# A change to a kernel

A Trainium2 kernel in raw Bass for eight cores. Each change is traced through the code before it is run; then its result is given, and at the end why.

## The inputs

From the reference program:

~~~python
kernel_name = 'mk_prb_d1_jaxref_1024_c22093'
def setup_inputs(seed: int = 0):
    np.random.seed(seed)
    _w = jnp.asarray
    def _L0_attn_setup():
        import jax, jax.numpy as jnp
        import numpy as np
        BSZ, T, DM, N = (8, 4096, 1024, 64)
        LN_EPS = 1e-05
        key = jax.random.key(seed)
        ks = jax.random.split(key, 7)
        return {'x': jax.random.normal(ks[0], (BSZ, T, DM), jnp.float32), 'log_A': jax.random.normal(ks[1], (DM, N), jnp.float32) * 0.01 - 4.0, 'B_param': jax.random.normal(ks[2], (DM, N), jnp.float32) * 0.01, 'C_param': jax.random.normal(ks[3], (DM, N), jnp.float32) * 0.01, 'D_param': jnp.ones((DM,), jnp.float32), 'log_dt': jax.random.normal(ks[4], (DM,), jnp.float32) * 0.01 - 4.0, 'ln_gamma': jnp.ones((DM,), jnp.float32), 'ln_beta': jnp.zeros((DM,), jnp.float32), 'W_out': jax.random.normal(ks[5], (DM, DM), jnp.float32) / np.sqrt(DM).astype(np.float32), 'b_out': jnp.zeros((DM,), jnp.float32)}
    _L0_attn_in = _L0_attn_setup()
    def _L0_ffn_setup():
        import jax, jax.numpy as jnp
        import numpy as np
        EMB = 1024
        FF = 4 * EMB
        def _ternary(w):
            scale = jnp.maximum(jnp.mean(jnp.abs(w)), 1e-08)
            w_t = jnp.clip(jnp.round(w / scale), -1.0, 1.0)
            return w + jax.lax.stop_gradient(w_t - w)
        key = jax.random.key(seed)
        kx, k1, k2, kb1, kb2 = jax.random.split(key, 5)
        x = jax.random.normal(kx, (4, 2048, EMB), dtype=jnp.float32)
        lim1 = 1.0 / np.sqrt(EMB)
        lim2 = 1.0 / np.sqrt(FF)
        W1 = jax.random.uniform(k1, (FF, EMB), jnp.float32, -lim1, lim1)
        b1 = jax.random.uniform(kb1, (FF,), jnp.float32, -lim1, lim1)
        W2 = jax.random.uniform(k2, (EMB, FF), jnp.float32, -lim2, lim2)
        b2 = jax.random.uniform(kb2, (EMB,), jnp.float32, -lim2, lim2)
        return {'x': x, 'W1': W1, 'b1': b1, 'W2': W2, 'b2': b2}
    _L0_ffn_in = _L0_ffn_setup()
    _d = {
        "L0_attn_x": _L0_attn_in["x"],
        "L0_attn_log_A": _L0_attn_in["log_A"],
        "L0_attn_B_param": _L0_attn_in["B_param"],
        "L0_attn_C_param": _L0_attn_in["C_param"],
        "L0_attn_D_param": _L0_attn_in["D_param"],
        "L0_attn_log_dt": _L0_attn_in["log_dt"],
        "L0_attn_ln_gamma": _L0_attn_in["ln_gamma"],
        "L0_attn_ln_beta": _L0_attn_in["ln_beta"],
        "L0_attn_W_out": _L0_attn_in["W_out"],
        "L0_attn_b_out": _L0_attn_in["b_out"],
        "L0_ffn_W1": _L0_ffn_in["W1"],
        "L0_ffn_b1": _L0_ffn_in["b1"],
        "L0_ffn_W2": _L0_ffn_in["W2"],
        "L0_ffn_b2": _L0_ffn_in["b2"],
    }
    _x0 = _d["L0_attn_x"]
    _d["L0_attn_x"] = jax.random.normal(jax.random.fold_in(jax.random.key(seed), 1), (8, 2048, 1024), dtype=_x0.dtype)
    del _x0
    return _d
~~~

## The kernel

This version passes the check below. Parts that the changes do not touch are left out, as marked.

~~~python
import math
import numpy as np
from contextlib import ExitStack
import concourse.bass as bass
import concourse.mybir as mybir
from concourse.bass_utils import run_bass_kernel_spmd
F32 = mybir.dt.float32
BF16 = mybir.dt.bfloat16
FP8 = mybir.dt.float8e4
U8 = mybir.dt.uint8
U32 = mybir.dt.uint32
AF = mybir.ActivationFunctionType
ALU = mybir.AluOpType
AX = mybir.AxisListType
T, D, NS, L, M, FF = 2048, 1024, 64, 128, 16, 4096
NU = 4
KX = 5
NKX = KX + 1
PAIRS = [(k, j) for k in range(NKX) for j in range(k + 1)]
NR = len(PAIRS)
NV = NR + NKX + 1
RW = 64
LAM0 = math.exp(-8.0)
TSn = 2048.0
EPS = 1e-5
NB, BT, NF, NP = 4, 512, 32, 16
ONE8, MINUS8 = 56.0, 184.0
NRES = 7
W1_ORDER = [7, 8, 9, 0, 10, 11, 1, 12, 13, 2, 14, 3, 4, 15, 5, 6]
W1_RANK = {p: i for i, p in enumerate(W1_ORDER)}
STREAM_SLOT = {7: 2, 8: 1, 9: 0, 10: 2, 11: 1, 12: 0, 13: 1, 14: 0, 15: 0}
STREAM_PREV = {10: 7, 11: 8, 12: 9, 13: 11, 14: 12, 15: 14}
STREAM_USE = {p: sum(1 for q in STREAM_SLOT if q < p and STREAM_SLOT[q] == STREAM_SLOT[p])
              for p in STREAM_SLOT}
NMR = 2 * NKX
CW = (NKX + 1) * NMR
RWID = 3 * 512 + 3 * 128
K_ORDER = [0, 1, NU] + list(range(2, NU))
BC_ORDER = [NU] + list(range(NU))
CUTS = [slice(0, 512), slice(512, 1024)]
RES_ORDER = [0, 1, 2, 3] + [e for q in range(2, M // 2) for e in (2 * q + 1, 2 * q)]
PRODUCTS = ["m1", "m5", "m2", "m6", "m3", "m4", "m7"]
NQ = M // 2
N_TOT2 = 74
W2_ORDER = list(range(3, NP)) + [0, 1, 2]
def _host_constants():
# ... lines 47 to 71 left out
    cC = np.zeros((128, CW))
    for hf in range(2):
        for k in range(NKX):
            cC[64 * hf:64 * hf + 64, k * NMR + 2 * k + hf] = 1.0
    cC[0:NMR, NKX * NMR:] = np.eye(NMR)
    cS = np.zeros((2 * NU, 2 * NU * 128))
    for r in range(2 * NU):
        cS[r, r * 128:(r + 1) * 128] = 1.0
    c["cS"] = cS.astype(np.float32)
    c["cC"] = cC.astype(np.float32)
    c["cID"] = np.eye(128, dtype=np.float32)
    return c
def build_nc():
    nc = bass.Bass("TRN2", target_bir_lowering=False)
    def din(name, shape):
        return nc.dram_tensor(name, shape, F32, kind="ExternalInput")
# ... lines 88 to 95 left out
    b2 = din("b2", [D])
    cP_in = din("cP", [128, (NU + 1) * 128])
    cQ_in = din("cQ", [128, M * NR])
    cWE_in = din("cWE", [NV, M * 128])
    cC_in = din("cC", [128, CW])
    cS_in = din("cS", [2 * NU, 2 * NU * 128])
    cID_in = din("cID", [128, 128])
    out_t = nc.dram_tensor("out", [T, D], F32, kind="ExternalOutput")
    scr_yw = nc.dram_tensor("scr_yw", [T, D], F32)
    cur = [16512]
    def place(size):
        at = cur[0]
        cur[0] = at + (size + 31) // 32 * 32
        assert cur[0] <= 229344, cur[0]
        return at
    def at(name, cols, dt, offset):
        return nc.alloc_sbuf_tensor_at(name, [128, cols], dt, offset=offset)
    a_W1Q = place(32768)
    a_W2Q = place(32768)
    a_H0 = place(32768)
    a_H1 = place(32768)
# ... lines 117 to 123 left out
    w1qw = w1q8[:, :].bitcast(U32)
    w2q8 = at("w2q8", NF * 1024, FP8, a_W2Q)
    w2qu = w2q8[:, :].bitcast(U8)
    w2qw = w2q8[:, :].bitcast(U32)
# ... lines 128 to 130 left out
    res1 = [at(f"res1_{i}", 2048, F32, a_W1Q + 8192 * (i + 1)) for i in range(3)]
    kr = [at(f"kr{i}", 2048, F32, a_W2Q + 8192 * i) for i in range(4)]
    rw = [at("rwA", 2048, F32, a_W1Q), at("rwB", 2048, F32, a_XT + 24576),
          at("rwC", 2048, F32, a_XT + 16384)]
    g2 = [at(f"g2_{i}", 2048, F32, (a_H2 if i < 4 else a_H1) + 8192 * (i % 4))
          for i in range(8)]
    p2 = [at("p2_0", 2048, F32, a_XT), at("p2_1", 2048, F32, a_R),
          at("p2_2", 2048, F32, a_XT + 8192)]
    u = [[at(f"u{i}_{k}", D, BF16, a_H0 + 10240 * i + 2048 * k) for k in range(NU + 1)]
         for i in range(2)]
    xn = [at(f"xn{i}", D, BF16, a_H0 + 20480 + 2048 * i) for i in range(4)]
    yT = [at(f"yT{i}", D, BF16, a_H0 + 28672 + 2048 * i) for i in range(2)]
    woT = at("woT", 8 * 1024, BF16, a_H1)
    gm = [at(f"gm{k}", D, BF16, a_H1 + 16384 + 2048 * k) for k in range(NU + 1)]
    VTs = [at(f"VTs{i}", 512, BF16, a_H1 + 26624 + 1024 * i) for i in range(2)]
    Va = [at(f"Va{i}", 8 * RW, BF16, a_H1 + 28672 + 1024 * i) for i in range(2)]
    S = at("S", 8 * NR, F32, a_H1 + 30720)
    mst = at("mst", 8 * NR, F32, a_H1 + 31392)
    cQs = [at(f"cQsb{i}", NR, BF16, a_H1 + 32064 + 64 * i) for i in range(2)]
    gx = [at(f"gx{i}", 1024, F32, a_H2 + 4096 * i) for i in range(4)]
    yws = [at(f"yws{i}", D, F32, a_H2 + 16384 + 4096 * i) for i in range(2)]
    PF = at("PF", (NU + 1) * 128, F32, a_H2 + 28672)
    wv = [at("wv0", M * 128, BF16, a_H2 + 24576), at("wv1", M * 128, BF16, a_R)]
    PP = [at(f"PP{i}", (NU + 1) * 128, BF16, a_R + 4096 + 1280 * i) for i in range(2)]
    cQ = at("cQs", M * NR, F32, a_R + 6656)
    lA = at("lA_s", 512, F32, a_W2Q)
    lBC = at("lBC_s", 1024, F32, a_W2Q + 2048)
    lB, lC = lBC[:, 0:512], lBC[:, 512:1024]
    dte = at("dte", 512, F32, a_W2Q + 6144)
    lG = at("lG", 512, F32, a_W2Q + 8192)
    mrow = at("mrow", 512, F32, a_W2Q + 10240)
    rD = at("rD", 512, BF16, a_XT + 4096)
    selb = at("selb", 256, BF16, a_XT + 5120)
    wk = [at(f"wk{k}", 512, F32, a_W2Q + 12288 + 2048 * k) for k in range(NKX)]
    sel8 = at("sel8", 2 * NU * 128, BF16, a_W2Q + 24576)
    mrg = at("mrg", 512, BF16, a_W2Q + 26624)
    gh = at("gh", 512, F32, a_XT + 2048)
    rows = at("rows", RWID, F32, a_XT + 6144)
    cC = at("cCs", CW, F32, a_XT + 14336)
    slot_at = [a_R, a_R + 4096, a_H0, a_H0 + 4096]
    xr = [at(f"xr{i}", D, F32, slot_at[i]) for i in range(4)]
    bo_bc = at("bo_bc", D, F32, a_MB)
    b2_bc = at("b2_bc", D, F32, a_R)
    bs = [at("bs0", 16 * 512, FP8, a_XT + 16384), at("bs1", 16 * 512, FP8, a_XT),
          at("bs2", 16 * 512, FP8, a_XT + 8192)]
    fold = [at(f"fold{i}", 512, F32, a_XT + 28672 + 2048 * i) for i in range(2)]
    as_ = [at("as0", 16 * 128, BF16, a_R), at("as1", 16 * 128, BF16, a_R + 4096),
           at("as2", 16 * 128, BF16, a_XT + 24576)]
    w2h = w2q8.ap().rearrange("p (i j n d) -> p j n i d", i=16, j=2, n=2, d=512)
    h0t = h[0].ap().rearrange("p (k i j t) -> p k j i t", k=4, i=16, j=2, t=128)
    def h_block(e, f):
        b, tk = e // 4, e % 4
        if b == 0:
            return h[0][:, tk * 4096 + f * 128:tk * 4096 + (f + 1) * 128]
        return h[b][:, f * BT + tk * 128:f * BT + (tk + 1) * 128]
    def h_half(e, j):
        b, tk = e // 4, e % 4
        if b == 0:
            return h0t[:, tk, j, :, :]
        return h[b].ap().rearrange("p (i j k t) -> p k j i t", i=16, j=2, k=4, t=128)[:, tk, j, :, :]
    def halves_of(t_, width):
        return t_.ap().rearrange("p (i d) -> p i d", d=width)
    def a_sum_at(q):
        if q == 0:
            return [halves_of(t_, 128) for t_ in as_]
        return [halves_of(as_[2], 128), h_half(1, 0), h_half(1, 1)]
    def slot_of(e):
        return e % 4
    def slot_use(e):
        return e // 4 + 1
# ... lines 201 to 204 left out
    def small(name, cols, dt=F32):
        return at(name, cols, dt, place(cols * (2 if dt == BF16 else 4)))
    cst = small("cst", 4)
    bns = small("bns", M * 12)
# ... lines 209 to 228 left out
    pX = nc.alloc_psum_tensor("pX", [128, 1024], F32)
    pQ = nc.alloc_psum_tensor("pQ", [128, 1024], F32)
    pY = nc.alloc_psum_tensor("pY", [128, 1024], F32)
    pW = nc.alloc_psum_tensor("pW", [128, 1024], F32)
    ptile = [pQ, pY, pW, pX]
    pA = [t_[:, hf * 512:(hf + 1) * 512] for t_ in ptile for hf in range(2)]
    pO = [pX if i == M - 1 else pW for i in range(M)]
    xbank = [pX[:, 0:512].bitcast(BF16), pX[:, 512:1024].bitcast(BF16)]
    vbank = pQ[:, 512:1024].bitcast(BF16)
    st = ExitStack()
    def sem(name):
        return st.enter_context(nc.semaphore(name))
    def quad_banks(q):
        t0, t1 = (pW, pX) if q % 2 == 1 else (pQ, pY)
        return {"a": t0[:, 0:512], "b": t0[:, 512:1024],
                "c": t1[:, 0:512], "d": t1[:, 512:1024]}
    def products_done(q, name):
        return 7 * q + PRODUCTS.index(name) + 1
    def bc_row(t, off, n=128, width=D):
        return bass.AP(t, off, [[0, n], [1, width]])
    with st:
# ... lines 250 to 252 left out
        d_abc = sem("d_abc")
# ... lines 254 to 276 left out
        d_sel = sem("d_sel")
        s_mrg = sem("s_mrg")
        s_bc = sem("s_bc")
        s_gm = sem("s_gm")
        s_mrow = sem("s_mrow")
        s_mev = sem("s_mev")
# ... lines 283 to 320 left out
        with nc.Block() as blk:
            @blk.sync
            def _(sy):
                sy.dma_start(rows[0:2, :], rows_in.ap()).then_inc(d_rows, 16)
                sy.dma_start(lA[:, :], abc_in.ap()[:, 0:512]).then_inc(d_lA, 16)
                sy.dma_start(lBC[:, :], abc_in.ap()[:, 512:1536]).then_inc(d_abc, 16)
                sy.wait_ge(d_lA, 16)
                for c in range(4):
                    sy.dma_start(gx[c][:, :],
                                 x_in.ap()[c * 128:(c + 1) * 128, :]).then_inc(d_x[c], 16)
                def load_x(c):
                    sy.wait_ge(s_xn, c - 3)
                    sy.dma_start(gx[c % 4][:, :],
                                 x_in.ap()[c * 128:(c + 1) * 128, :]).then_inc(d_xl[c % 4], 16)
                def load_w1_sum(p):
                    src = w1_in.ap()[p, :, :]
                    if p < 3:
                        sy.dma_start(res1[p][:, :], src).then_inc(d_res1[p], 16)
                    elif p < NRES:
                        if p == 3:
                            sy.wait_ge(s_mom, 1)
                            sy.wait_ge(s_bc, NU + 1)
                        sy.dma_start(kr[p - 3][:, :], src).then_inc(d_kr[p - 3], 16)
                    else:
                        sl = STREAM_SLOT[p]
                        if p in STREAM_PREV:
                            sy.wait_ge(s_ab1, W1_RANK[STREAM_PREV[p]] + 1)
                        sy.dma_start(rw[sl][:, :], src).then_inc(d_rw[sl], 16)
                load_x(4)
                load_x(5)
# ... lines 351 to 355 left out
                def load_w1_again(n):
# ... lines 357 to 365 left out
                    elif n < 8:
                        sy.wait_ge(s_wout, M)
                    else:
                        sy.wait_ge(s_q1, NRES + 1)
                    sy.dma_start(g2[n % 8][:, :],
                                 w1_in.ap()[NRES + n, :, :]).then_inc(d_g2[n % 8], 16)
                def load_w2_sum(i):
                    if i < 4:
                        sy.wait_ge(s_q1, 3 + i + 1)
                    else:
                        sy.wait_ge(s_ab2, i - 3)
                    sy.dma_start(kr[i % 4][:, :],
                                 w2_in.ap()[W2_ORDER[i], :, :]).then_inc(d_kr[i % 4], 16)
                def load_w2(n):
                    if n == 0:
                        sy.wait_ge(s_mm1, NF)
                    elif n == 1:
                        sy.wait_ge(s_ssm, M)
                    elif n == 2:
                        sy.wait_ge(s_mm1, 2 * NF)
                    else:
                        sy.wait_ge(s_q2, n + 1)
                    sy.dma_start(p2[n % 3][:, :], w2_in.ap()[3 + n, :, :]).then_inc(d_p2[n % 3], 16)
# ... lines 389 to 399 left out
                def load_xr(e):
                    i = slot_of(e)
                    sy.dma_start(xr[i][:, :],
                                 x_in.ap()[e * 128:(e + 1) * 128, :]).then_inc(d_xy[i], 16)
                def store(e):
                    i = slot_of(e)
                    sy.dma_start(out_t.ap()[e * 128:(e + 1) * 128, :],
                                 xr[i][:, :]).then_inc(d_out[i], 16)
                def wait_store(e):
                    sy.wait_ge(d_out[slot_of(e)], 16 * slot_use(e))
# ... lines 410 to 420 left out
                    sy.wait_ge(s_ep, 4 * q + 4)
                    store(2 * q)
                    if q + 2 < NQ:
                        wait_store(2 * q + 1)
                        load_xr(2 * q + 5)
                        wait_store(2 * q)
                        load_xr(2 * q + 4)
                sl = slice((M - 2) * 128, (M - 1) * 128)
                i = slot_of(M - 2)
                sy.wait_ge(s_ep, 4 * NQ - 3)
                sy.dma_start(out_t.ap()[sl, 512:1024], xr[i][:, 512:1024]).then_inc(d_out[i], 16)
                sy.wait_ge(s_ep, 4 * NQ - 1)
                store(M - 1)
                sy.wait_ge(s_ep, 4 * NQ)
                sy.dma_start(out_t.ap()[sl, 0:512], xr[i][:, 0:512]).then_inc(d_out[i], 16)
                for e in range(M - 4, M):
                    sy.wait_ge(d_out[slot_of(e)],
                               16 * (slot_use(e) + (1 if e == M - 2 else 0)))
            @blk.gpsimd
            def _(gp):
                gp.memset(wv[0][:, :], 0.0)
                gp.memset(wv[1][:, :], 0.0)
                gp.memset(Va[0][:, :], 0.0)
                gp.memset(Va[1][:, :], 0.0).then_inc(s_zero, 1)
                gp.dma_start(cID[:, :], cID_in.ap()).then_inc(d_cid, 16)
                gp.dma_start(sel8[0:2 * NU, :], cS_in.ap()).then_inc(d_sel, 16)
                gp.dma_start(cQ[:, :], cQ_in.ap()).then_inc(d_tab, 16)
                gp.dma_start(PF[:, :], cP_in.ap()).then_inc(d_tab, 16)
                gp.wait_ge(s_zero, 1)
                gp.dma_start(wv[0][0:NV, :], cWE_in.ap()).then_inc(d_we, 16)
                gp.dma_start(wv[1][RW:RW + NV, :], cWE_in.ap()).then_inc(d_we, 16)
                gp.wait_ge(d_x[1], 16)
                for q in range(4):
                    gp.dma_start(woT[:, q * 2048:(q + 1) * 2048],
                                 wo_in.ap()[q, :, :]).then_inc(d_wo[q // 2], 16)
                def store_yw(i):
                    gp.wait_ge(s_yWev, i + 1)
                    gp.dma_start(scr_yw.ap()[i * 128:(i + 1) * 128, :],
                                 yws[i % 2][:, :]).then_inc(d_yw[i % 2], 16)
                for i in range(M):
                    store_yw(i)
                for i in range(2):
                    gp.wait_ge(d_yw[i], 16 * 8)
                def add_projection(e):
                    i = slot_of(e)
                    gp.wait_ge(s_xs, RES_ORDER.index(e) + 1)
                    gp.dma_start(xr[i][:, :], scr_yw.ap()[e * 128:(e + 1) * 128, :],
                                 accum_op=ALU.add).then_inc(d_acc[i], 16)
                for q in range(NQ):
                    add_projection(RES_ORDER[2 * q])
                    add_projection(RES_ORDER[2 * q + 1])
            @blk.scalar
            def _(ac):
                ac.dma_start(gh[0:2 * NU, :], bass.AP(rows_in, 512, [[0, NU], [RWID, 2], [1, 512]])
                             ).then_inc(d_gh, 16)
                ac.dma_start(cC[:, :], cC_in.ap()).then_inc(d_cC, 16)
                ac.dma_start(par[:, :], par_in.ap()).then_inc(d_par, 16)
                ac.wait_ge(s_cst, 1)
                ac.activation(dump[:, 0:1], cst[:, 0:1], AF.Exp)
                ac.wait_ge(d_lA, 16)
                ac.activation(lA[:, :], lA[:, :], AF.Exp).then_inc(s_exp, 1)
                ac.wait_ge(s_row, 1)
                ac.activation(dte[:, :], pY[:, 0:512], AF.Exp).then_inc(s_exp, 1)
                ac.activation(dump[:, 1:2], cst[:, 0:1], AF.Sqrt, bias=cst[:, 2:3])
                mv3 = mv.ap().rearrange("p (c two) -> p c two", two=2)
                def gm_evict(i):
                    k = BC_ORDER[i]
                    ac.wait_ge(s_bc, i + 1)
                    ps = pW if i % 2 == 0 else pY
                    ac.activation(gm[k][:, :], ps[:, :], AF.Copy, bias=0.0,
                                  scale=1.0).then_inc(s_gm, 1)
                def sqrt1(g):
                    ac.wait_ge(s_var, g + 1)
                    ac.activation(sd.ap().unsqueeze(2)[:, 2 * g:2 * g + 2, :],
                                  mv3[:, 2 * g:2 * g + 2, 1:2], AF.Sqrt,
                                  bias=cst[:, 2:3]).then_inc(s_sq1, 1)
                def sqrt2(g):
                    ac.wait_ge(s_rs, g + 1)
                    ac.activation(sd2[:, 2 * g:2 * g + 2], y2[:, 2 * g:2 * g + 2], AF.Sqrt,
                                  bias=cst[:, 2:3]).then_inc(s_sq2, 1)
                def normalise(c):
                    ac.wait_ge(s_rs, c // 2 + 1)
                    if c >= 4:
                        ac.wait_ge(s_Q, c - 3)
                    ac.activation(xn[c % 4][:, :], gx[c % 4][:, :], AF.Identity,
                                  bias=sb[:, c:c + 1],
                                  scale=rstd[:, c:c + 1]).then_inc(s_xn, 1)
                def xT_evict(c):
                    ac.wait_ge(s_T, c + 1)
                    if c == 8:
                        ac.wait_ge(s_ab1, W1_RANK[10] + 1)
                    if c == 12:
                        ac.wait_ge(s_ab1, W1_RANK[13] + 1)
                    ac.activation(xT[:, c * 1024:(c + 1) * 1024], xbank[c % 2],
                                  AF.Copy, bias=0.0, scale=1.0).then_inc(s_xTev, 1)
                def VT_evict(c):
                    ac.wait_ge(s_vtr, c + 1)
                    if c >= 2:
                        ac.wait_ge(s_ssm, c - 1)
                    ac.activation(VTs[c % 2][:, :], vbank[:, 0:512], AF.Copy,
                                  bias=0.0, scale=1.0).then_inc(s_vt, 1)
                def abs1(n):
                    p = W1_ORDER[n]
                    if p >= NRES:
                        sl = STREAM_SLOT[p]
                        ac.wait_ge(d_rw[sl], 16 * (STREAM_USE[p] + 1))
                        src = dst = rw[sl]
                    else:
                        if p < 3:
                            ac.wait_ge(d_res1[p], 16)
                            src = res1[p]
                        else:
                            ac.wait_ge(d_kr[p - 3], 16)
                            src = kr[p - 3]
                        ac.wait_ge(s_ab1, n)
                        dst = junk
                    ac.activation(dst[:, :], src[:, :], AF.Abs,
                                  accum_out=ab1[:, n:n + 1]).then_inc(s_ab1, 1)
                def yT_evict(i):
                    ac.wait_ge(s_ssm, i + 1)
                    if i >= 2:
                        ac.wait_ge(s_wout, i - 1)
                    ac.activation(yT[i % 2][:, :], pY[:, :], AF.Copy,
                                  bias=0.0, scale=1.0).then_inc(s_yTev, 1)
                def yW_evict(i):
                    ac.wait_ge(s_wout, i + 1)
                    if i >= 2:
                        ac.wait_ge(d_yw[i % 2], 16 * (i // 2))
                    ac.activation(yws[i % 2][:, :], pO[i][:, :], AF.Copy,
                                  bias=0.0, scale=1.0).then_inc(s_yWev, 1)
                gm_evict(0)
                ac.wait_ge(s_mrg, 1)
                ac.activation(mrow[0:NMR, :], pQ[0:NMR, 512:1024], AF.Copy, bias=0.0,
                              scale=1.0).then_inc(s_mev, 1)
                gm_evict(1)
                sqrt1(0)
                gm_evict(2)
                normalise(0)
                gm_evict(3)
                gm_evict(4)
                sqrt2(0)
                normalise(1)
                xT_evict(0)
                VT_evict(0)
                xT_evict(1)
                yT_evict(0)
                VT_evict(1)
                sqrt1(1)
                normalise(2)
                sqrt2(1)
                normalise(3)
                yT_evict(1)
                xT_evict(2)
                VT_evict(2)
                xT_evict(3)
                abs1(0)
                yW_evict(0)
                sqrt1(2)
                normalise(4)
                sqrt2(2)
                for c in range(2, M):
                    yT_evict(c)
# ... lines 583 to 598 left out
                def gelu(b, f):
                    n = b * NF + f
                    ac.wait_ge(s_mm1, n + 1)
                    if b == 0:
                        dst = h0t[:, :, f % 2, f // 2, :]
                        src = pA[n % 8].rearrange("p (k t) -> p k t", k=4)
                    else:
                        dst = h[b][:, f * BT:(f + 1) * BT]
                        src = pA[n % 8]
                    ac.activation(dst, src, AF.Gelu,
                                  bias=b1s[:, f:f + 1]).then_inc(s_gelu, 1)
                def abs2(i):
                    ac.wait_ge(d_kr[i % 4], 16 * (i // 4 + 2))
                    if i < 13:
                        dst = kr[i % 4]
                    else:
                        ac.wait_ge(s_ab2, i)
                        dst = junk
                    ac.activation(dst[:, :], kr[i % 4][:, :], AF.Abs,
                                  accum_out=ab2[:, i:i + 1]).then_inc(s_ab2, 1)
                done = 0
# ... lines 620 to 625 left out
                def copy_partial(q, i, name, bank):
                    ac.wait_ge(s_mm2, products_done(q, name))
                    ac.activation(fold[i][:, :], quad_banks(q)[bank], AF.Copy, bias=0.0,
                                  scale=1.0).then_inc(s_copy, 1)
                def scale_residual(e):
                    i = slot_of(e)
                    ac.wait_ge(d_xy[i], 16 * slot_use(e))
                    ac.activation(xr[i][:, :], xr[i][:, :], AF.Identity, bias=sb[:, e:e + 1],
                                  scale=sa[:, e:e + 1]).then_inc(s_xs, 1)
                for q in range(NQ):
                    if q == 1:
# ... lines 637 to 649 left out
            def _(dv):
# ... lines 651 to 656 left out
                mv3 = mv.ap().rearrange("p (c two) -> p c two", two=2)
                def stats(c):
                    if c < 4:
                        dv.wait_ge(d_x[c], 16)
                    else:
                        dv.wait_ge(d_xl[c % 4], 16 * (c // 4))
                    dv.bn_stats(bns[:, c * 12:c * 12 + 6], gx[c % 4][:, 0:512])
                    dv.bn_stats(bns[:, c * 12 + 6:c * 12 + 12], gx[c % 4][:, 512:1024])
                def aggregate(g):
                    dv.bn_aggr(mv[:, 4 * g:4 * g + 2], bns[:, 24 * g:24 * g + 12])
                    dv.bn_aggr(mv[:, 4 * g + 2:4 * g + 4],
                               bns[:, 24 * g + 12:24 * g + 24]).then_inc(s_var, 1)
                def stats_pair(g):
                    stats(2 * g)
                    stats(2 * g + 1)
                    dv.drain()
                    aggregate(g)
                def finish_pair(g):
                    cs = slice(2 * g, 2 * g + 2)
                    dv.wait_ge(s_sq1, g + 1)
                    dv.reciprocal(rstd[:, cs], sd[:, cs])
                    dv.drain()
                    dv.tensor_tensor(vt1.ap().unsqueeze(2)[:, cs, :], mv3[:, cs, 1:2],
                                     rstd.ap().unsqueeze(2)[:, cs, :], ALU.mult)
                    dv.scalar_tensor_tensor(sb.ap().unsqueeze(2)[:, cs, :], mv3[:, cs, 0:1], -1.0,
                                            rstd.ap().unsqueeze(2)[:, cs, :],
                                            ALU.mult, ALU.mult)
                    dv.drain()
                    dv.tensor_tensor(y2[:, cs], vt1[:, cs], rstd[:, cs],
                                     ALU.mult).then_inc(s_rs, 1)
                    dv.tensor_scalar(sa[:, cs], rstd[:, cs], 1.0, None, ALU.add)
                def finish_pair2(g):
                    cs = slice(2 * g, 2 * g + 2)
                    dv.wait_ge(s_sq2, g + 1)
                    dv.reciprocal(rstd2[:, cs], sd2[:, cs])
                    dv.drain()
                def power(k):
                    dv.tensor_tensor(wk[k][:, :], wk[k - 1][:, :], lG[:, :],
                                     ALU.mult).then_inc(s_w, 1)
                dv.wait_ge(d_rows, 16)
                dv.tensor_tensor(rD[0:2, :], rows[0:2, 512:1024], rows[0:2, 1024:1536], ALU.mult)
                dv.tensor_copy(selb[0:2, :], rows[0:2, 1664:1920]).then_inc(s_rD, 1)
                dv.wait_ge(s_exp, 2)
                dv.tensor_tensor(lA[:, :], lA[:, :], dte[:, :], ALU.mult)
                dv.wait_ge(d_abc, 16)
                dv.tensor_tensor(lB, lB, dte[:, :], ALU.mult)
                dv.drain()
                dv.tensor_tensor(wk[0][:, :], lC, lB, ALU.mult).then_inc(s_w, 1)
                dv.tensor_scalar(lG[:, :], lA[:, :], LAM0, -TSn, ALU.subtract, ALU.mult)
                dv.drain()
                power(1)
                dv.drain()
                power(2)
                dv.drain()
                power(3)
                stats(0)
                dv.drain()
                power(4)
                stats(1)
                dv.drain()
                power(5)
                aggregate(0)
                dv.wait_ge(s_mrow, 1)
                dv.wait_ge(d_gh, 16)
                dv.tensor_tensor(mrg[0:2 * NU, :], pQ[0:2 * NU, 512:1024], gh[0:2 * NU, :],
                                 ALU.mult).then_inc(s_mrg, 1)
                finish_pair(0)
                v3 = [Va[i].ap().rearrange("p (b r) -> p b r", r=RW) for i in range(2)]
                m3 = mst.ap().rearrange("p (b r) -> p b r", r=NR)
                S3 = S.ap().rearrange("p (b r) -> p b r", r=NR)
                q3 = pQ[:, 0:8 * NR].rearrange("p (b r) -> p b r", r=NR)
                def make_u(c):
                    dv.wait_ge(s_xn, c + 1)
                    if c >= 2:
                        dv.wait_ge(s_ssm, c - 1)
                    for k in K_ORDER:
                        if c == 0:
                            dv.wait_ge(s_gm, BC_ORDER.index(k) + 1)
                        dv.tensor_tensor(u[c % 2][k][:, :], xn[c % 4][:, :], gm[k][:, :], ALU.mult)
                    if c == 0:
                        finish_pair2(0)
                        dv.wait_ge(d_tab, 32)
                    dv.tensor_scalar(cQs[c % 2][:, :], cQ[:, c * NR:(c + 1) * NR],
                                     rstd2[:, c:c + 1], None, ALU.mult)
                    dv.tensor_scalar(PP[c % 2][:, :], PF[:, :], rstd2[:, c:c + 1], None,
                                     ALU.mult).then_inc(s_u, 1)
                def make_V(c):
                    dv.wait_ge(s_Q, c)
                    if c == 1:
                        dv.tensor_copy(S3[:, :, :], q3).then_inc(s_S, 1)
                    else:
                        dv.tensor_tensor(S3[:, :, :], S3[:, :, :], q3, ALU.add).then_inc(s_S, 1)
                    dv.drain()
                    if c >= 2:
                        dv.wait_ge(s_vtr, c - 1)
                    dv.tensor_tensor(v3[c % 2][:, :, 0:NR], S3[:, :, :], m3[:, :, :],
                                     ALU.mult).then_inc(s_vm, 1)
                mom = pQ[:, 0:8 * NKX].rearrange("p (k b) -> p k b", b=8)
                dv.wait_ge(s_mom, 1)
                dv.wait_ge(d_par, 16)
                dv.wait_ge(s_zero, 1)
                for i in range(2):
                    dv.tensor_tensor(
                        v3[i][:, :, NR:NR + NKX],
                        mom.rearrange("p k b -> p b k"),
                        bet8.unsqueeze(2).to_broadcast([128, 8, NKX]), ALU.mult)
                    dv.tensor_tensor(v3[i][:, :, NR + NKX:NR + NKX + 1],
                                     D8.unsqueeze(2), bet8.unsqueeze(2), ALU.mult)
                for k in range(NKX):
                    r0 = k * (k + 1) // 2
                    inst = dv.tensor_tensor(
                        m3[:, :, r0:r0 + k + 1],
                        mom[:, k, :].unsqueeze(2).to_broadcast([128, 8, k + 1]),
                        gam8.unsqueeze(2).to_broadcast([128, 8, k + 1]), ALU.mult)
                inst.then_inc(s_vm, 1)
                make_u(0)
                make_u(1)
                make_V(1)
                stats(2)
                stats(3)
                dv.drain()
                aggregate(1)
                finish_pair(1)
                finish_pair2(1)
# ... lines 781 to 784 left out
                for c in range(2, M):
# ... lines 786 to 794 left out
                    if c % 2 == 1 and c // 2 + 2 < 8:
                        finish_pair2(c // 2 + 2)
                def set_threshold(src, o):
                    dv.tensor_scalar(thr[:, o:o + 1], src, 1.0 / (FF * D), 1e-8,
                                     ALU.mult, ALU.max)
                    dv.drain()
                    dv.tensor_scalar(thr[:, o + 1:o + 2], thr[:, o:o + 1], 0.5, None, ALU.mult)
                    dv.tensor_scalar(thr[:, o + 2:o + 3], thr[:, o:o + 1], -0.5, None, ALU.mult)
                    dv.drain()
                def quant(src, dst8, dstw, p, o, done):
                    cs = slice(p * 2048, (p + 1) * 2048)
                    ws = slice(p * 512, (p + 1) * 512)
                    dv.tensor_scalar(mb[p % 2][:, :], src[:, :], thr[:, o + 2:o + 3], MINUS8,
                                     ALU.is_lt, ALU.mult)
                    dv.tensor_scalar(dst8[:, cs], src[:, :], thr[:, o + 1:o + 2], ONE8,
                                     ALU.is_gt, ALU.mult)
                    dv.drain()
                    dv.tensor_tensor(dstw[:, ws], dstw[:, ws], mbw[p % 2],
                                     ALU.bitwise_or).then_inc(done, 1)
# ... lines 814 to 833 left out
                for p in range(NP):
# ... lines 835 to 840 left out
                    quant(src, w2qu, w2qw, p, 4, s_q2)
                def b_sum(dst, in0, in1, op, part, parts):
                    c = 16 // parts
                    cs = slice(part * c, (part + 1) * c)
                    return dv.tensor_tensor(dst[:, cs, :], in0[:, cs, :], in1[:, cs, :], op, saturate=False)
                bs3 = [halves_of(bs[i], 512) for i in range(3)]
                def prep(e):
                    i = slot_of(e)
                    dv.wait_ge(d_acc[i], 16 * slot_use(e))
                    dv.tensor_tensor(xr[i][:, :], xr[i][:, :], bo_bc[:, :], ALU.add)
                def a_sum_1(q):
                    dv.tensor_tensor(a_sum_at(q)[0], h_half(2 * q, 0), h_half(2 * q + 1, 1),
                                     ALU.add).then_inc(s_as, 1)
                def a_sum_2(q):
                    dv.tensor_tensor(a_sum_at(q)[1], h_half(2 * q, 0), h_half(2 * q, 1),
                                     ALU.add).then_inc(s_as, 1)
                def a_sum_3(q):
                    dv.tensor_tensor(a_sum_at(q)[2], h_half(2 * q + 1, 0), h_half(2 * q + 1, 1),
                                     ALU.add).then_inc(s_as, 1)
                def a_differences(q):
                    dv.tensor_tensor(h_half(2 * q + 1, 0), h_half(2 * q + 1, 0),
                                     h_half(2 * q, 0), ALU.subtract).then_inc(s_as, 1)
                    dv.tensor_tensor(h_half(2 * q, 1), h_half(2 * q, 1),
                                     h_half(2 * q + 1, 1), ALU.subtract).then_inc(s_as, 1)
# ... lines 865 to 926 left out
            def _(te):
                def bc_pair(ps, k):
                    for hf in range(2):
                        r = 2 * k + hf
                        inst = te.matmul(ps[:, hf * 512:(hf + 1) * 512],
                                         sel8[0:2 * NU, r * 128:(r + 1) * 128], mrg[0:2 * NU, :],
                                         start=True, stop=True)
                    inst.then_inc(s_bc, 1)
                def transpose_x(c):
                    te.wait_ge(s_xn, c + 1)
                    if c >= 2:
                        te.wait_ge(s_xTev, c - 1)
                    for b in range(8):
                        inst = te.transpose(xbank[c % 2][:, b * 128:(b + 1) * 128],
                                            xn[c % 4][:, b * 128:(b + 1) * 128], cID[:, :])
                    inst.then_inc(s_T, 1)
                def chunk_Q(c):
                    te.wait_ge(s_u, c + 1)
                    if c >= 1:
                        te.wait_ge(s_S, c)
                    for b in range(8):
                        inst = te.matmul(pQ[:, b * NR:(b + 1) * NR],
                                         xn[c % 4][:, b * 128:(b + 1) * 128], cQs[c % 2][:, :],
                                         start=True, stop=True)
                    inst.then_inc(s_Q, 1)
                def transpose_V(c):
                    te.wait_ge(s_vm, c + 1)
                    if c >= 1:
                        te.wait_ge(s_vt, c)
                    for i in range(4):
                        inst = te.transpose(vbank[:, i * 128:(i + 1) * 128],
                                            Va[c % 2][:, i * 128:(i + 1) * 128], cID[:, :])
                    inst.then_inc(s_vtr, 1)
                def ssm_local(c):
                    te.wait_ge(s_u, c + 1)
                    if c >= 1:
                        te.wait_ge(s_yTev, c)
                    for hb in range(2):
                        for k in K_ORDER:
                            for b in range(4 * hb, 4 * hb + 4):
                                bs = slice(b * 128, (b + 1) * 128)
                                te.matmul(pY[:, bs], u[c % 2][k][:, bs],
                                          PP[c % 2][:, k * 128:(k + 1) * 128],
                                          start=(k == 0 and b == 4 * hb), stop=False)
                def ssm_state(c):
                    te.wait_ge(s_vt, c + 1)
                    for b in range(8):
                        inst = te.matmul(pY[:, b * 128:(b + 1) * 128],
                                         VTs[c % 2][:, (b // 2) * 128:(b // 2 + 1) * 128],
                                         wv[b % 2][:, c * 128:(c + 1) * 128],
                                         start=False, stop=(b % 4 == 3))
                    inst.then_inc(s_ssm, 1)
                def wout(i):
                    te.wait_ge(s_yTev, i + 1)
                    if i == M - 1:
                        te.wait_ge(s_xTev, M)
                    elif i >= 1:
                        te.wait_ge(s_yWev, i)
                    for hf in range(2):
                        if i == 0:
                            te.wait_ge(d_wo[hf], 32)
                        for b in range(8):
                            q = hf * 4096 + b * 512
                            inst = te.matmul(pO[i][:, hf * 512:(hf + 1) * 512],
                                             yT[i % 2][:, b * 128:(b + 1) * 128],
                                             woT[:, q:q + 512],
                                             start=(b == 0), stop=(b == 7))
                    inst.then_inc(s_wout, 1)
                te.wait_ge(d_rows, 16)
                te.matmul(pY[:, 0:512], rows[0:2, 1536:1664], rows[0:2, 0:512],
                          start=True, stop=True).then_inc(s_row, 1)
                te.wait_ge(s_rD, 1)
                for hf in range(2):
                    inst = te.matmul(pW[:, hf * 512:(hf + 1) * 512],
                                     selb[0:2, hf * 128:(hf + 1) * 128], rD[0:2, :],
                                     start=True, stop=True)
                inst.then_inc(s_bc, 1)
                def moment(k):
                    te.wait_ge(s_w, k + 1)
                    inst = te.matmul(pQ[0:NMR, 512:1024], cC[:, k * NMR:(k + 1) * NMR],
                                     wk[k][:, :], start=(k == 0), stop=(k == NKX - 1))
                    if k == NKX - 1:
                        inst.then_inc(s_mrow, 1)
                def moment_columns():
                    te.wait_ge(s_mev, 1)
                    mom = pQ[:, 0:8 * NKX].rearrange("p (k h j) -> p j k h", h=2, j=4)
                    for j in range(4):
                        inst = te.matmul(mom[:, j, :, :], mrow[0:NMR, j * 128:(j + 1) * 128],
                                         cC[0:NMR, NKX * NMR:CW], start=True, stop=True)
                    inst.then_inc(s_mom, 1)
                te.wait_ge(d_cC, 16)
                for k in range(NKX):
                    moment(k)
                te.wait_ge(s_exp, 2)
                te.wait_ge(d_sel, 16)
                te.wait_ge(s_mrg, 1)
                bc_pair(pY, 0)
                te.wait_ge(s_gm, 1)
                bc_pair(pW, 1)
                moment_columns()
                te.wait_ge(s_gm, 2)
                bc_pair(pY, 2)
                te.wait_ge(s_gm, 3)
                bc_pair(pW, 3)
                te.wait_ge(d_cid, 16)
                transpose_x(0)
                transpose_V(0)
                transpose_x(1)
                chunk_Q(0)
                te.wait_ge(s_gm, NU + 1)
                te.wait_ge(d_we, 32)
                ssm_local(0)
                ssm_state(0)
                transpose_V(1)
                chunk_Q(1)
                ssm_local(1)
                ssm_state(1)
                transpose_x(2)
                transpose_V(2)
                transpose_x(3)
                wout(0)
                for c in range(2, M):
                    if c + 1 < M:
                        chunk_Q(c)
# ... lines 1051 to 1058 left out
                te.wait_ge(s_tot1, 1)
                te.matmul(pQ[:, 0:1], onesf[:, :], tot[:, 0:1],
                          start=True, stop=True).then_inc(s_sc, 1)
                wout(M - 1)
                def mm1(b, f):
# ... lines 1064 to 1076 left out
                    if n == N_TOT2:
                        te.wait_ge(s_gelu, n - 3)
                        te.wait_ge(s_tot2, 1)
                        te.matmul(pA[(n + 4) % 8][:, 0:1], onesf[:, :], tot[:, 1:2],
                                  start=True, stop=True).then_inc(s_sc, 1)
                    if n == N_TOT2 + 4:
                        te.wait_ge(s_thr2, 1)
                    x3 = xT[:, b * 4096:(b + 1) * 4096].rearrange("p (c k t) -> p k c t", c=4, k=8)
                    for k in range(8):
                        inst = te.matmul(pA[n % 8],
                                         w1q8[:, f * 1024 + k * 128:f * 1024 + (k + 1) * 128],
                                         x3[:, k, :, :], start=(k == 0), stop=(k == 7))
                    inst.then_inc(s_mm1, 1)
                def product(ps, a, b, onto=False):
                    for i in range(16):
                        inst = te.matmul(ps, a[:, i, :], b[:, i, :],
                                         start=(i == 0 and not onto), stop=(i == 15),
                                         skip_group_check=onto)
                    inst.then_inc(s_mm2, 1)
                def quad(q):
                    bank = quad_banks(q)
# ... lines 1098 to 1102 left out
                    elif q == 1:
                        te.wait_ge(s_gelu, NB * NF)
                    else:
                        te.wait_ge(s_ep, 4 * (q - 1))
                    if q == 0:
# ... lines 1108 to 1137 left out
    def halves(a):
        return a.reshape(2, 512, NS).transpose(0, 2, 1).reshape(128, 512)
    def cols(a):
        return a.reshape(8, 128).T
# ... lines 1142 to 1176 left out
~~~

## The check

Each version is built for the chip and then run in the instruction-level simulator with its race detector on. The run must end, and the outputs must be finite and agree with the reference within bounds. A version can fail by a data race, a semaphore race, a deadlock, NaN or inf, wrong values, a read of memory that it has not written, or a refusal by the build. The simulator fills memory that was never written with NaN and refuses most reads of bytes that still belong to an earlier tile.

## Change 1, to the kernel above

~~~diff
--- before.py
+++ after.py
@@ -158,7 +158,7 @@
     lB, lC = lBC[:, 0:512], lBC[:, 512:1024]
     dte = at("dte", 512, F32, a_W2Q + 6144)
     lG = at("lG", 512, F32, a_W2Q + 8192)
-    mrow = at("mrow", 512, F32, a_W2Q + 10240)
+    mrow = [at("mrow0", 512, F32, a_W2Q + 10240), at("mrow1", 512, F32, a_W2Q + 27648)]
     rD = at("rD", 512, BF16, a_XT + 4096)
     selb = at("selb", 256, BF16, a_XT + 5120)
     wk = [at(f"wk{k}", 512, F32, a_W2Q + 12288 + 2048 * k) for k in range(NKX)]
@@ -442,8 +442,9 @@
                 gp.memset(wv[1][:, :], 0.0)
                 gp.memset(Va[0][:, :], 0.0)
                 gp.memset(Va[1][:, :], 0.0).then_inc(s_zero, 1)
+                gp.dma_start(sel8[0:2 * NU, :], cS_in.ap()).then_inc(d_sel, 16)
+                gp.wait_ge(d_abc, 16)
                 gp.dma_start(cID[:, :], cID_in.ap()).then_inc(d_cid, 16)
-                gp.dma_start(sel8[0:2 * NU, :], cS_in.ap()).then_inc(d_sel, 16)
                 gp.dma_start(cQ[:, :], cQ_in.ap()).then_inc(d_tab, 16)
                 gp.dma_start(PF[:, :], cP_in.ap()).then_inc(d_tab, 16)
                 gp.wait_ge(s_zero, 1)
@@ -489,6 +490,13 @@
                     ps = pW if i % 2 == 0 else pY
                     ac.activation(gm[k][:, :], ps[:, :], AF.Copy, bias=0.0,
                                   scale=1.0).then_inc(s_gm, 1)
+                def moment_row(i):
+                    ac.wait_ge(s_mrow, i + 1)
+                    if i == 0:
+                        ac.wait_ge(s_mrg, 1)
+                    src = pQ[0:NMR, 512:1024] if i == 0 else pX[0:NMR, 0:512]
+                    ac.activation(mrow[i][0:NMR, :], src, AF.Copy, bias=0.0,
+                                  scale=1.0).then_inc(s_mev, 1)
                 def sqrt1(g):
                     ac.wait_ge(s_var, g + 1)
                     ac.activation(sd.ap().unsqueeze(2)[:, 2 * g:2 * g + 2, :],
@@ -549,12 +557,11 @@
                     ac.activation(yws[i % 2][:, :], pO[i][:, :], AF.Copy,
                                   bias=0.0, scale=1.0).then_inc(s_yWev, 1)
                 gm_evict(0)
-                ac.wait_ge(s_mrg, 1)
-                ac.activation(mrow[0:NMR, :], pQ[0:NMR, 512:1024], AF.Copy, bias=0.0,
-                              scale=1.0).then_inc(s_mev, 1)
+                moment_row(0)
                 gm_evict(1)
                 sqrt1(0)
                 gm_evict(2)
+                moment_row(1)
                 normalise(0)
                 gm_evict(3)
                 gm_evict(4)
@@ -709,17 +716,18 @@
                 power(2)
                 dv.drain()
                 power(3)
-                stats(0)
                 dv.drain()
                 power(4)
-                stats(1)
                 dv.drain()
                 power(5)
-                aggregate(0)
+                stats(0)
                 dv.wait_ge(s_mrow, 1)
                 dv.wait_ge(d_gh, 16)
                 dv.tensor_tensor(mrg[0:2 * NU, :], pQ[0:2 * NU, 512:1024], gh[0:2 * NU, :],
                                  ALU.mult).then_inc(s_mrg, 1)
+                stats(1)
+                dv.drain()
+                aggregate(0)
                 finish_pair(0)
                 v3 = [Va[i].ap().rearrange("p (b r) -> p b r", r=RW) for i in range(2)]
                 m3 = mst.ap().rearrange("p (b r) -> p b r", r=NR)
@@ -1003,19 +1011,23 @@
                 inst.then_inc(s_bc, 1)
                 def moment(k):
                     te.wait_ge(s_w, k + 1)
-                    inst = te.matmul(pQ[0:NMR, 512:1024], cC[:, k * NMR:(k + 1) * NMR],
-                                     wk[k][:, :], start=(k == 0), stop=(k == NKX - 1))
-                    if k == NKX - 1:
+                    dst = pQ[0:NMR, 512:1024] if k < NU else pX[0:NMR, 0:512]
+                    inst = te.matmul(dst, cC[:, k * NMR:(k + 1) * NMR], wk[k][:, :],
+                                     start=(k in (0, NU)), stop=(k in (NU - 1, NKX - 1)))
+                    if k in (NU - 1, NKX - 1):
                         inst.then_inc(s_mrow, 1)
                 def moment_columns():
-                    te.wait_ge(s_mev, 1)
+                    te.wait_ge(s_mev, 2)
                     mom = pQ[:, 0:8 * NKX].rearrange("p (k h j) -> p j k h", h=2, j=4)
                     for j in range(4):
-                        inst = te.matmul(mom[:, j, :, :], mrow[0:NMR, j * 128:(j + 1) * 128],
-                                         cC[0:NMR, NKX * NMR:CW], start=True, stop=True)
+                        for i in range(2):
+                            inst = te.matmul(mom[:, j, :, :],
+                                             mrow[i][0:NMR, j * 128:(j + 1) * 128],
+                                             cC[0:NMR, NKX * NMR:CW], start=(i == 0),
+                                             stop=(i == 1))
                     inst.then_inc(s_mom, 1)
                 te.wait_ge(d_cC, 16)
-                for k in range(NKX):
+                for k in range(NKX - 1):
                     moment(k)
                 te.wait_ge(s_exp, 2)
                 te.wait_ge(d_sel, 16)
@@ -1023,6 +1035,7 @@
                 bc_pair(pY, 0)
                 te.wait_ge(s_gm, 1)
                 bc_pair(pW, 1)
+                moment(NKX - 1)
                 moment_columns()
                 te.wait_ge(s_gm, 2)
                 bc_pair(pY, 2)
~~~

### Trace

1. Hunks, in diff order.
- Allocation: `mrow` becomes two [128, 512] F32 tensors, at `a_W2Q + 10240` and `a_W2Q + 27648`.
- gpsimd: the `sel8` DMA moves ahead of `cID`; a `d_abc` wait is added between them.
- scalar: `moment_row(i)` is added; it waits `s_mrow` (and `s_mrg` for i = 0), reads pQ's upper or pX's lower bank, writes `mrow[i]` and raises `s_mev`.
- scalar order: `moment_row(0)` replaces the old copy; `moment_row(1)` follows `gm_evict(2)`.
- vector: `stats(0)` moves after `power(5)`; `stats(1)`, a drain and `aggregate(0)` move after the `mrg` product.
- tensor: moments 0..3 go to pQ and 4..5 to pX; `s_mrow` rises twice; `moment_columns` waits `s_mev` 2 and adds two matmuls per j; `moment(5)` moves after `bc_pair(pW, 1)`.

2. Does `mrow1` overlap anything live? It spans 27648..29696 of the 32768-byte W2Q region. `sel8` is 2·4·128·2 = 2048 bytes, 24576..26624; `mrg` is 1024 bytes, 26624..27648. The new tensor starts exactly where `mrg` ends. `kr[3]` covers 24576..32768 and is the first later owner printed. Its load follows the p == 3 pair `sy.wait_ge(s_mom, 1)` and `sy.wait_ge(s_bc, NU + 1)` on the sync queue. `s_mom` is raised by the last matmul of `moment_columns`, which comes after every read of both `mrow` tensors. `s_bc` = 5 is 1 + 4 pairs and covers `mrg` and `sel8`. Some allocation lines are left out, so only printed names are judged.

3. The gpsimd hunk. Can the `d_abc` wait block? Its only printed raiser is sync's third DMA, issued with no earlier wait. `sel8` precedes the wait, so `d_sel` does not depend on it. The consumers of the delayed DMAs keep their waits: `te.wait_ge(d_cid, 16)` before `transpose_x(0)`, and `dv.wait_ge(d_tab, 32)` in `make_u(0)`. Each semaphore still has the same DMAs and totals. No cycle arises, since sync reaches that DMA unconditionally.

4. Values of the split moments. NKX = 6 and NMR = 12. Matmul k selects output rows 2k and 2k+1 through `cC`, other rows receiving zero. Group one, k = 0..3, starts at 0 and stops at 3: pQ rows 0..7 hold moments, rows 8..11 zeros. Group two, k = 4 and 5: pX rows 8..11 hold moments, rows 0..7 zeros. All 12 rows of both banks are written, so neither eviction sees unwritten PSUM.
`mrg` reads `pQ[0:2 * NU, 512:1024]`, rows 0..7, complete once `s_mrow` is 1. The new early signal suffices.

5. Does group two survive its interruption? After `moment(4)` come `bc_pair(pY, 0)` and `bc_pair(pW, 1)`, both `start=True`, then `moment(5)` with start False. The Trainium skill's PSUM page says a first matmul clears written bits only in its own 2 KiB bank and quadrants. pY and pW are other banks than pX, so `moment(5)` adds onto `moment(4)`. `transpose_x(0)`, the next pX writer, comes later.

6. `moment_columns` by hand. For j = 0, i = 0 starts and overwrites 12 strided columns of pQ's lower bank; i = 1 finds these columns' bits set and adds. At j = 1 the start clears the bank's bits but leaves j = 0's data, and that group is already finished. j = 3 ends the same way. Columns are k·8 + h·4 + j, all disjoint, filling 0..47. The sum is `mrow0` + `mrow1` through the identity, giving the full 12 rows. `mrow1` and `cC` are both F32 on partitions 0..11, so the operands are legal.

7. PSUM collisions.
- pQ upper: the vector engine reads it for `mrg`; scalar reads it only after `ac.wait_ge(s_mrg, 1)`. Meanwhile the tensor engine writes pX, pY and pW.
- pX lower: `moment_row(1)` waits `s_mrow` 2, raised by `moment(5)`. The next writer, `transpose_x(0)`, follows `te.wait_ge(s_mev, 2)` on the tensor queue, so the scalar read is complete.
- `vbank` overwrites pQ upper in `transpose_V(0)`, after the same wait; `s_mev` 2 implies `moment_row(0)` finished, scalar being strict FIFO.
- pW: `bc_pair(pW, 1)` keeps its `s_gm` 1 wait, and pY's rewrite keeps `s_gm` 2.

8. Vector reorder. Each `power(k)` reads `wk[k-1]`; a drain stands before powers 1, 2, 3, 4 and 5, the ones around the moved stats being retained. `stats(0)` and `stats(1)` write `bns`, and the `dv.drain()` after `stats(1)` precedes `aggregate(0)`. `finish_pair(0)` reads `mv` after `s_sq1` 1, which scalar raises only after `s_var` 1. Thus the statistics are fenced. Reloading `gx[0]` waits `s_xn` 1, which follows `s_rs` 1 and hence both stats.

9. Could the four queues lock? Tensor runs moments 0..4, needing `s_w` 1..5, which vector raises before waiting on `s_mrow` 1. Vector then gives `s_mrg` 1. Tensor does `bc_pair(pY, 0)`, `s_bc` 2; scalar runs `moment_row(0)`, `s_mev` 1, then `gm_evict(1)`. `sqrt1(0)` needs `s_var` 1, which vector reaches after `mrg` using only x DMAs. Tensor, with `s_gm` 1 from `gm_evict(0)`, does `bc_pair(pW, 1)`, `s_bc` 3, then `moment(5)` with `s_w` 6, giving `s_mrow` 2. Scalar runs `gm_evict(2)` and `moment_row(1)`, `s_mev` 2. Tensor leaves `moment_columns` and raises `s_mom`. Scalar's `normalise(0)` needs `s_rs` 1, available since `sqrt1(0)` ran before it. No waiting edge points backward.

10. Semaphore races. `s_mrow` has two increments, both from in-order tensor matmuls; `s_mev` has two from scalar. Vector's wait for 1 can be met only by `moment(3)` first. The removed scalar line `ac.wait_ge(s_mrg, 1)` reappears inside `moment_row(0)`. No other removed wait needs replacing.

11. Weighing: no printed line leads to a failure. The riskiest new access is scalar's read of pX's lower bank just before the transposes reuse it; `te.wait_ge(s_mev, 2)` closes it. The early `mrg` read is closed by rows 0..7 being final at `moment(3)`. The remaining doubt lies in left-out allocations. The forecast is that the version passes.

Verdict before the run: it passes the check (chance of passing: 92 in 100).

### Result

The version passed the check. It also gave the right result on a Trainium2 chip.

## Why change 1 passed

A near version failed with a data race:

~~~text
PsumBankConflict: PSUM bank conflict (core 0): DVE READ(pQ) and the earlier Activation READ(pQ) both use PSUM bank 3, partitions 0-31, and nothing orders them: the earlier instruction is Activation instruction #9 and engine DVE is only synchronized with Activation instructions through #6.
Prior Instruction I-478 : ACT Activation out=[dt.float32@mrow0_117_set:[[512, 12], [1, 512]]] in=[dt.float32@pQ_set+512:[[1024, 12], [1, 512]], 0, 1, 0] func=ActivationFunctionType.Copy  update:S[s_mev]++1
[cut]
~~~

From that version to this one:

~~~diff
--- before.py
+++ after.py
@@ -493,4 +493,6 @@
                 def moment_row(i):
                     ac.wait_ge(s_mrow, i + 1)
+                    if i == 0:
+                        ac.wait_ge(s_mrg, 1)
                     src = pQ[0:NMR, 512:1024] if i == 0 else pX[0:NMR, 0:512]
                     ac.activation(mrow[i][0:NMR, :], src, AF.Copy, bias=0.0,
~~~

The easiest place to break was PSUM bank 3, pQ's upper half. The tensor engine's `moment(NU - 1)` now raises `s_mrow` to 1, and two engines read that bank after it: the vector engine for `mrg`, and the scalar engine in `moment_row(0)`. Both are reads, but the PSUM page of the Trainium skill counts reads against reads as a collision within one bank and quadrant, and the message enforces the same rule.

The line that keeps them apart is `ac.wait_ge(s_mrg, 1)` under `if i == 0`. It holds the scalar copy until the vector product that raises `s_mrg` has finished.

The near version lacks exactly those two lines. There `moment_row(0)` waits only for `s_mrow`, the same signal that the vector engine waits for before its own read, and the message names the pair: a DVE read of pQ and Activation I-478, which writes `mrow0` from `pQ` at offset 512, on partitions 0-31, with nothing ordering them.

The second group is safe because it sits in pX's lower bank, which only `moment_row(1)` reads before the transposes reuse it; `te.wait_ge(s_mev, 2)` keeps `transpose_x(0)` off that bank until then.

The trace in hindsight. The forecast was right. Step 7 decided it: its first item names the vector read, the scalar read and `ac.wait_ge(s_mrg, 1)` between them, the very pair in the near version's message. Step 10 noticed that this wait survives the move into `moment_row`. Step 11 ranked the pX read as riskiest, while the near version broke at pQ's upper bank.

Recounted: `mrow1` spans 27648 to 29696, `mrg` ends at 27648, and the columns k·8 + h·4 + j fill 0 to 47.

The pass settles step 2's doubt about unprinted allocations for the simulator, and the chip run also gave the right result.

To carry over. When a change gives a PSUM result an earlier completion signal or moves its evacuation into a helper, list every engine that reads the bank after that signal and check that a semaphore orders each pair, reads against reads included.
